# A change to a kernel

A Trainium2 kernel in raw Bass. Each change is traced through the code before it is run; then its result is given, and at the end why.

## The inputs

From the reference program:

~~~python
kernel_name = 'mk_seq_preln_d1_jaxref_r2_230921'
_drawn_inputs = setup_inputs
def setup_inputs(seed: int=0):
    np.random.seed(seed)
    _w = jnp.asarray
    def _L0_attn_setup():
        import jax, jax.numpy as jnp
        from jax import lax
        import numpy as np
        B, S, D, H = (4, 1024, 512, 16)
        HD = D // H
        EPS = 1e-08
        LN_EPS = 1e-05
        key = jax.random.key(seed)
        ks = jax.random.split(key, 8)
        sc = 1.0 / np.sqrt(D)
        return {'x': jax.random.normal(ks[0], (B, S, D), jnp.float32), 'time_mix_r': jnp.full((1, 1, D), 0.5, jnp.float32), 'time_mix_k': jnp.full((1, 1, D), 0.5, jnp.float32), 'time_mix_v': jnp.full((1, 1, D), 0.5, jnp.float32), 'W_r': jax.random.normal(ks[1], (D, D), jnp.float32) * sc, 'W_k': jax.random.normal(ks[2], (D, D), jnp.float32) * sc, 'W_v': jax.random.normal(ks[3], (D, D), jnp.float32) * sc, 'W_o': jax.random.normal(ks[4], (D, D), jnp.float32) * sc, 'time_decay': jax.random.normal(ks[5], (H, HD), jnp.float32) * 0.1 - 5.0, 'time_first': jax.random.normal(ks[6], (H, HD), jnp.float32) * 0.1, 'ln_gamma': jnp.ones((D,), jnp.float32), 'ln_beta': jnp.zeros((D,), jnp.float32)}
    _L0_attn_in = _L0_attn_setup()
    def _L0_ffn_setup():
        import jax, jax.numpy as jnp
        import numpy as np
        D_MODEL = 512
        D_FF = 1408
        N_EXPERTS = 8
        key = jax.random.key(seed)
        k_in, k1, k2, k3 = jax.random.split(key, 4)
        scale = 0.02
        inputs = jax.random.normal(k_in, (4, N_EXPERTS * 1024, D_MODEL), dtype=jnp.float32)
        w1 = jax.random.normal(k1, (N_EXPERTS, D_MODEL, D_FF), dtype=jnp.float32) * scale
        w3 = jax.random.normal(k3, (N_EXPERTS, D_MODEL, D_FF), dtype=jnp.float32) * scale
        w2 = jax.random.normal(k2, (N_EXPERTS, D_FF, D_MODEL), dtype=jnp.float32) * scale
        return {'inputs': inputs, 'w1': w1, 'w3': w3, 'w2': w2}
    _L0_ffn_in = _L0_ffn_setup()
    _d = {'L0_attn_x': _L0_attn_in['x'], 'L0_attn_time_mix_r': _L0_attn_in['time_mix_r'], 'L0_attn_time_mix_k': _L0_attn_in['time_mix_k'], 'L0_attn_time_mix_v': _L0_attn_in['time_mix_v'], 'L0_attn_W_r': _L0_attn_in['W_r'], 'L0_attn_W_k': _L0_attn_in['W_k'], 'L0_attn_W_v': _L0_attn_in['W_v'], 'L0_attn_W_o': _L0_attn_in['W_o'], 'L0_attn_time_decay': _L0_attn_in['time_decay'], 'L0_attn_time_first': _L0_attn_in['time_first'], 'L0_attn_ln_gamma': _L0_attn_in['ln_gamma'], 'L0_attn_ln_beta': _L0_attn_in['ln_beta'], 'L0_ffn_w1': _L0_ffn_in['w1'], 'L0_ffn_w3': _L0_ffn_in['w3'], 'L0_ffn_w2': _L0_ffn_in['w2']}
    _x0 = _d['L0_attn_x']
    _d['L0_attn_x'] = jax.random.normal(jax.random.fold_in(jax.random.key(seed), 1), (4, 2048, 512), dtype=_x0.dtype)
    del _x0
    return _d
def setup_inputs(seed=0):
    import zlib
    import numpy as np
    out = dict(_drawn_inputs(seed))
    spreads = {'L0_attn_time_mix_r': (0.5, 0.2),
     'L0_attn_time_mix_k': (0.5, 0.2),
     'L0_attn_time_mix_v': (0.5, 0.2),
     'L0_attn_ln_gamma': (1.0, 0.2),
     'L0_attn_ln_beta': (0.0, 0.1)}
    factors = {'L0_attn_time_decay': 31.984, 'L0_attn_time_first': 54.661}
    for name, (base, spread) in spreads.items():
        noise = np.random.default_rng([zlib.crc32(name.encode()), seed]).standard_normal(out[name].shape)
        drawn = base * np.exp(spread * noise) if base else spread * noise
        out[name] = jnp.asarray(drawn.astype(out[name].dtype))
    for name, factor in factors.items():
        out[name] = (out[name] * factor).astype(out[name].dtype)
    return out
~~~

## The kernel

This version passes the check below. Parts that the changes do not touch are left out, as marked.

~~~python
from contextlib import ExitStack
import concourse.bass as bass
from concourse import mybir
ALU = mybir.AluOpType
ACT = mybir.ActivationFunctionType
F32 = mybir.dt.float32
F32R = mybir.dt.float32r
P = 128
T = 512
EPS = 1e-8
LN_EPS = 1e-5
LOWEST = -1e38
LOG_EXP = "natural_log_exp_and_others"
KIND_K, KIND_V, KIND_R = range(3)
def known(count):
    return max(count, 0) if isinstance(count, int) else count
FREE = 4
class Step:
    def __init__(self, b, i, per_batch):
        self.b, self.i, self.per_batch = b, i, per_batch
    def nth(self, n, of, ahead=0):
        return self.b * (self.per_batch * of) + ((self.i + ahead) * of + n)
def time_mixing(nc, sem, x, mix_in, wT_in, decay_in, first_in, gamma_in, beta_in, x2):
    B, S, D = x.shape
    C = D // P
# ... lines 26 to 31 stand in the diff
        def psum(name, shape):
            return ctx.enter_context(nc.psum_tensor(name, shape, F32))
        w_hi = sb("w_hi", [P, 4, C, D], F32R)
        w_lo = sb("w_lo", [P, 4, C, D], F32R)
# ... lines 36 to 39 left out
        mixc = sb("mixc", [P, 3, C])
# ... lines 41 to 46 left out
        xin = sb("xin", [P, 2, D])
        bn_x = sb("bn_x", [P, 2, 6])
        mv_x = sb("mv_x", [P, 2, 2])
        ln_x = sb("ln_x", [P, 2])
# ... lines 51 to 57 stand in the diff
        vv = sb("vv", [P, C, T])
        sig = sb("sig", [P, C, T])
        M = sb("M", [P, 2, 1 + T])
        A = sb("A", [P, 2, T])
        E = sb("E", [P, 2, T])
        S_ = sb("S_", [P, 2, 1 + T])
# ... lines 64 to 66 left out
        logm_c = sb("logm_c", [P, C])
        acc_c = sb("acc_c", [P, C])
        rw = sb("rw", [P, C, S])
# ... lines 70 to 74 left out
        var_h = sb("var_h", [P, C])
        ln_h = sb("ln_h", [P, C])
        rstd_h = sb("rstd_h", [P, C])
# ... lines 78 to 95 stand in the diff
            sem, ("xbn", "xstat", "xlog", "xrstd", "xnormed", "x_turned", "shift_kept", "xT_made", "diff_made"))
        (mix_made, hi_made, lo_made, chunk_used, kind_summed, kind_out) = map(
            sem, ("mix_made", "hi_made", "lo_made", "chunk_used", "kind_summed", "kind_out"))
        (start_set, peak_in, peak_made, peak_kept, fade_arg, fade_made, fresh_arg, fresh_made,
         mass_made, mass_kept, log_made, logm_in, logm_made, logm_kept, gap_made) = map(
            sem, ("start_set", "peak_in", "peak_made", "peak_kept", "fade_arg", "fade_made", "fresh_arg", "fresh_made",
                  "mass_made", "mass_kept", "log_made", "logm_in", "logm_made", "logm_kept", "gap_made"))
        (keep_made, add_made, e1_made, e2_made, keep_arg, addv_made, acc_in, acc_made, acc_kept,
         e1_arg, e2_arg, add_arg, den_made, e1a_made, e2v_made, num_made, gated, den_log, den_inv, rw_made, rw_bn) = map(
            sem, ("keep_made", "add_made", "e1_made", "e2_made", "keep_arg", "addv_made", "acc_in", "acc_made", "acc_kept",
                  "e1_arg", "e2_arg", "add_arg", "den_made", "e1a_made", "e2v_made", "num_made", "gated", "den_log", "den_inv",
                  "rw_made", "rw_bn"))
        (chan_stats, head_sum, head_copied, dev_made, dev_sq, dev_sum, head_var, head_log, head_rstd,
         scale_made, shift_mul, shift_made, y_made, yhi_made, ylo_made, out_summed, x2_made) = map(
            sem, ("chan_stats", "head_sum", "head_copied", "dev_made", "dev_sq", "dev_sum", "head_var", "head_log",
                  "head_rstd", "scale_made", "shift_mul", "shift_made", "y_made", "yhi_made", "ylo_made",
                  "out_summed", "x2_made"))
        x_tiles = x.rearrange("b (n p) d -> (b n) p d", p=P)
        x2_tiles = x2.rearrange("(n p) d -> n p d", p=P)
        stage = rw[:, :, 0:D]
        def whole(program, eng):
            program(0, True, True, False)
            with eng.Fori(1, B - 1) as b:
                program(b, True, True, True)
            program(B - 1, True, False, True)
            program(B, False, False, True)
# ... lines 122 to 130 stand in the diff
            with nc.allow_non_contiguous_dma(reason="per-channel vectors, once"):
                for n, m in enumerate(mix_in):
                    sp.dma_start(mixc[:, n, :], m.rearrange("(c p) -> p c", p=P)).then_inc(const_loaded, 16)
                for tile, src in ((decay, decay_in), (bonus, first_in), (gamma, gamma_in), (beta, beta_in)):
                    sp.dma_start(tile[:], src.rearrange("(c p) -> p c", p=P)).then_inc(const_loaded, 16)
            def load_x(s, n, ahead):
                sp.wait_ge(x_turned, known(s.nth(n - 1, TT, ahead)))
                tile = x_tiles[bass.ds(s.b * (NB * TT) + ((s.i + ahead) * TT + n), 1)]
                sp.dma_start(xin[:, n % 2:n % 2 + 1, :], tile.rearrange("o p d -> p o d")).then_inc(x_loaded[n % 2], 16)
            first = Step(0, 0, NB)
            load_x(first, 0, 0)
            load_x(first, 1, 0)
            for n in range(4):
                sp.wait_ge(w_lo_made, C * n)
                sp.dma_start(stage, wT_in[n].rearrange("(c p) d -> p c d", p=P)).then_inc(w_loaded, 16)
                if n == 0:
                    load_x(first, 2, 0)
# ... lines 148 to 155 stand in the diff
                    if here and (more or i < NB - 1):
                        load_x(s, 2, 1)
                        load_x(s, 3, 1)
                    if here and (more or i < NB - 2):
                        load_x(s, 0, 2)
                        load_x(s, 1, 2)
                    if behind:
                        for n in range(TT + 2):
                            if n < TT:
                                sp.wait_ge(x2_made, known(s.nth(n - 1, TT, -NB) + FREE))
                                tile = x_tiles[bass.ds(b * (NB * TT) + ((i - NB) * TT + n), 1)]
                                sp.dma_start(xres[:, n % 2:n % 2 + 1, :],
                                             tile.rearrange("o p d -> p o d")).then_inc(xres_loaded[n % 2], 16)
                            if n >= 2:
# ... lines 170 to 179 stand in the diff
            g_.memset(ident[:], 0.0).then_inc(ident_zero, 1)
            g_.memset(same_head[:], 1.0 / HD).then_inc(ident_zero, 1)
            pool.wait_ge(ident_zero, 2)
            g_.affine_select(out=ident[:], in_=ident[:], compare_op=ALU.not_equal, fill=1.0, base=0,
                             pattern=[[-1, P]], channel_multiplier=1).then_inc(ident_made, 1)
            heads = same_head[:].rearrange("p (h k) -> p h k", k=HD)
            g_.affine_select(out=heads, in_=heads, compare_op=ALU.is_ge, fill=0.0, base=0,
                             pattern=[[-HD, P // HD], [0, HD]], channel_multiplier=1).then_inc(ident_made, 1)
            pool.wait_ge(ident_made, 2)
            g_.affine_select(out=heads, in_=heads, compare_op=ALU.is_ge, fill=0.0, base=HD - 1,
                             pattern=[[HD, P // HD], [0, HD]], channel_multiplier=-1).then_inc(ident_made, 1)
            for n in range(4):
                for c in range(C):
                    pool.wait_ge(w_hi_made, C * n + c + 1)
                    g_.tensor_tensor(w_lo[:, n, c, :], stage[:, c, :], w_hi[:, n, c, :].bitcast(F32),
# ... lines 195 to 201 stand in the diff
                pool.wait_ge(acc_made, known(s.nth(g - 1, C)))
                g_.tensor_tensor(E[:, g % 2, :], kk[:, g, :], M[:, g % 2, 1:], ALU.subtract).then_inc(fresh_arg, 1)
            def log_mass(s, g):
                pool.wait_ge(log_made, known(s.nth(g + 1, C)))
                g_.tensor_tensor(S_[:, g % 2, 1:], M[:, g % 2, 1:], S_[:, g % 2, 1:], ALU.add).then_inc(logm_made, 1)
            def weigh(s, g):
                pool.wait_ge(den_made, known(s.nth(g + 1, C)))
                pool.wait_ge(acc_kept, known(s.nth(g + 1, C)))
# ... lines 210 to 251 stand in the diff
                    mix_low(first, kind, 0, c)
            whole(program, pool)
        @block.tensor
        def _(pe):
            def turn(s, n, ahead=0):
                pe.wait_ge(xnormed, known(s.nth(n + 1, TT, ahead)))
                pe.wait_ge(xT_made, known(s.nth(n - 1, TT, ahead)))
# ... lines 259 to 261 left out
            def project(s, kind, ahead=0):
                for c in range(C):
                    pe.wait_ge(lo_made, known(s.nth(C * kind + c + 1, 3 * C, ahead)))
                    for g in range(C):
                        if c == 0:
                            pe.wait_ge(kind_out, known(s.nth(C * kind + g + 1 - C, 3 * C, ahead)))
                        cols = slice(g * P, (g + 1) * P)
                        hi, lo = w_hi[:, kind, c, cols], w_lo[:, kind, c, cols]
                        pe.matmul(acc_ps[g][:], hi, mix_hi[:, c, :], start=(c == 0), stop=False)
                        pe.matmul(acc_ps[g][:], hi, mix_lo[:, c, :], start=False, stop=False)
                        mm = pe.matmul(acc_ps[g][:], lo, mix_hi[:, c, :], start=False, stop=(c == C - 1))
# ... lines 273 to 276 left out
            def head_sums(b):
                pe.wait_ge(chan_stats, b * 1)
                pe.wait_ge(x2_made, known(Step(b, 0, NB).nth(-1, TT, -NB) + FREE))
                pe.matmul(out_ps[0][:, 0:2 * C], same_head[:], mv_rw[:].rearrange("p a c -> p (a c)"),
                          start=True, stop=True).then_inc(head_sum, 1)
# ... lines 282 to 295 stand in the diff
                mm.then_inc(out_summed, 1)
            def program(b, here, more, behind):
                for i in range(NB):
                    s = Step(b, i, NB)
                    ahead = here and (more or i < NB - 1)
# ... lines 301 to 303 left out
                    if here:
                        project(s, KIND_R)
                    if behind and i == 0:
                        head_sums(b)
# ... lines 308 to 319 stand in the diff
            for n in range(TT):
                turn(first, n)
            pe.wait_ge(w_lo_made, 4 * C)
# ... lines 323 to 326 left out
        def _(act):
            f = nc.scalar.activation
            act.preload_act_table_set(LOG_EXP)
            def copy_turned(s, n, ahead=0):
                act.wait_ge(x_turned, known(s.nth(n + 1, TT, ahead)))
                if n == 0:
                    act.wait_ge(shift_kept, known(s.nth(1, 1, ahead)))
                f(xT[:, :, 1 + n * P:1 + (n + 1) * P], tp_ps[n % 2][:], ACT.Copy).then_inc(xT_made, 1)
# ... lines 335 to 339 left out
            def mix_high(s, kind, ahead, c):
                act.wait_ge(mix_made, known(s.nth(C * kind + c + 1, 3 * C, ahead)))
                if c < C - 1:
# ... lines 343 to 349 stand in the diff
                f(kk[:, g, :], acc_ps[g][:], ACT.Copy).then_inc(kind_out, 1)
            def copy_v(s, g, ahead=0):
                act.wait_ge(kind_summed, known(s.nth(C * KIND_V + g + 1, 3 * C, ahead)))
                act.wait_ge(e2v_made, known(s.nth(g + 1, C, ahead - 1)))
                f(vv[:, g, :], acc_ps[g][:], ACT.Copy).then_inc(kind_out, 1)
            def copy_r(s, g):
                act.wait_ge(kind_summed, known(s.nth(C * KIND_R + g + 1, 3 * C)))
                act.wait_ge(gated, known(s.nth(g + 1, C, -1)))
                f(sig[:, g, :], acc_ps[g][:], ACT.Sigmoid).then_inc(kind_out, 1)
            def fade(s, g):
                act.wait_ge(fade_arg, known(s.nth(g + 1, C)))
                f(A[:, g % 2, :], A[:, g % 2, :], ACT.Exp).then_inc(fade_made, 1)
# ... lines 362 to 364 left out
            def mass_log(s, g):
                act.wait_ge(mass_kept, known(s.nth(g + 1, C)))
                f(S_[:, g % 2, 1:], S_[:, g % 2, 1:], ACT.Ln, bias=eps[:]).then_inc(log_made, 1)
            def gates(s, g):
                j, n = g % 2, known(s.nth(g + 1, C))
                act.wait_ge(logm_kept, n)
                f(S_[:, j, 1:], M[:, j, 0:T], ACT.Relu, bias=bonus[:, g:g + 1], scale=-1.0).then_inc(e1_arg, 1)
                act.wait_ge(keep_arg, n)
                f(A[:, j, :], A[:, j, :], ACT.Exp).then_inc(keep_made, 1)
# ... lines 374 to 377 left out
                f(S_[:, j, 1:], S_[:, j, 1:], ACT.Exp, scale=-1.0).then_inc(e1_made, 1)
                act.wait_ge(e2_arg, n)
                f(M[:, j, 0:T], M[:, j, 0:T], ACT.Exp, scale=-1.0).then_inc(e2_made, 1)
            def inverse(s, g):
                act.wait_ge(den_made, known(s.nth(g + 1, C)))
                f(A[:, g % 2, :], A[:, g % 2, :], ACT.Ln).then_inc(den_log, 1)
                act.wait_ge(den_log, known(s.nth(g + 1, C)))
                f(A[:, g % 2, :], A[:, g % 2, :], ACT.Exp, scale=-1.0).then_inc(den_inv, 1)
            def head_rstds(b):
                act.wait_ge(head_var, b * 1)
# ... lines 388 to 412 stand in the diff
                        if here:
                            mass_log(s, g)
                        if ahead and g < 2:
# ... lines 416 to 437 stand in the diff
                        if here and g == 1:
                            for n in range(C):
                                copy_r(s, n)
# ... lines 441 to 447 left out
            first = Step(0, 0, NB)
            for n in range(4):
                act.wait_ge(w_loaded, 16 * (n + 1))
                for c in range(C):
                    f(w_hi[:, n, c, :], stage[:, c, :], ACT.Copy).then_inc(w_hi_made, 1)
                if n == 0:
                    for pair in range(2):
                        x_rstd(first, pair)
                        copy_turned(first, 2 * pair)
                        copy_turned(first, 2 * pair + 1)
            for c in range(C):
                mix_high(first, KIND_K, 0, c)
            for g in range(C):
                copy_k(first, g)
            for c in range(C):
                mix_high(first, KIND_V, 0, c)
            whole(program, act)
        @block.vector
        def _(dve):
# ... lines 467 to 469 left out
            dve.sem_inc(x2_made, FREE)
            def x_stats(s, pair, ahead=0):
                for n in (2 * pair, 2 * pair + 1):
                    dve.wait_ge(x_loaded[n % 2], known(s.nth(n // 2 + 1, TT // 2, ahead) * 16))
                    v.bn_stats(bn_x[:, n % 2, :], xin[:, n % 2, :]).then_inc(xbn, 1)
                for n in (2 * pair, 2 * pair + 1):
                    dve.wait_ge(xbn, known(s.nth(n + 1, TT, ahead)))
                    dve.sem_inc(passed, 1)
                    ins = v.bn_aggr(mv_x[:, n % 2, :], bn_x[:, n % 2, :])
                ins.then_inc(xstat, 1)
            def x_norm(s, pair, ahead=0):
                dve.wait_ge(xrstd, known(s.nth(pair + 1, 2, ahead)))
                for n in (2 * pair, 2 * pair + 1):
                    v.tensor_scalar(xin[:, n % 2, :], xin[:, n % 2, :], mv_x[:, n % 2, 0:1], rstd_x[:, n % 2:n % 2 + 1],
                                    ALU.subtract, ALU.mult).then_inc(xnormed, 1)
            def keep_shift(s, ahead=0):
                dve.wait_ge(mix_made, known(s.nth(0, 3 * C, ahead)))
                if (s.i + ahead) % NB == 0:
                    v.memset(xT[:, :, 0:1], 0.0).then_inc(shift_kept, 1)
                else:
                    v.tensor_copy(xT[:, :, 0:1], xT[:, :, T:T + 1]).then_inc(shift_kept, 1)
            def difference(s, ahead=0):
                dve.wait_ge(xT_made, known(s.nth(TT, TT, ahead)))
                for c in range(C):
# ... lines 494 to 501 stand in the diff
                    ins = v.memset(tile[:], value)
                ins.then_inc(start_set, 1)
# ... lines 504 to 509 stand in the diff
                v.tensor_copy(M[:, j, 0:1], peak_c[:, g:g + 1]).then_inc(peak_in, 1)
                dve.wait_ge(kind_out, known(s.nth(C * KIND_K + g + 1, 3 * C)))
                v.tensor_tensor_scan(M[:, j, 1:], decay[:, g:g + 1].to_broadcast([P, T]), kk[:, g, :],
                                     peak_c[:, g:g + 1], ALU.add, ALU.max).then_inc(peak_made, 1)
            def fade(s, g):
                j = g % 2
                dve.wait_ge(peak_made, known(s.nth(g + 1, C)))
                dve.wait_ge(rw_made, known(s.nth(g - 1, C)))
                v.scalar_tensor_tensor(A[:, j, :], M[:, j, 0:T], decay[:, g:g + 1], M[:, j, 1:],
                                       ALU.add, ALU.subtract).then_inc(fade_arg, 1)
                v.tensor_copy(peak_c[:, g:g + 1], M[:, j, T:T + 1]).then_inc(peak_kept, 1)
            def mass(s, g):
                j = g % 2
                dve.wait_ge(fresh_made, known(s.nth(g + 1, C)))
                v.tensor_tensor_scan(S_[:, j, 1:], A[:, j, :], E[:, j, :], mass_c[:, g:g + 1],
                                     ALU.mult, ALU.add).then_inc(mass_made, 1)
                v.tensor_copy(S_[:, j, 0:1], logm_c[:, g:g + 1]).then_inc(logm_in, 1)
                dve.wait_ge(mass_made, known(s.nth(g + 1, C)))
                v.tensor_copy(mass_c[:, g:g + 1], S_[:, j, T:T + 1]).then_inc(mass_kept, 1)
            def gap(s, g):
# ... lines 530 to 532 left out
                v.tensor_tensor(M[:, j, 0:T], S_[:, j, 0:T], kk[:, g, :], ALU.subtract).then_inc(gap_made, 1)
                v.tensor_copy(logm_c[:, g:g + 1], S_[:, j, T:T + 1]).then_inc(logm_kept, 1)
                dve.wait_ge(gap_made, known(s.nth(g + 1, C)))
                v.tensor_scalar(A[:, j, :], M[:, j, 0:T], decay[:, g:g + 1], 0.0, ALU.add, ALU.min).then_inc(keep_arg, 1)
                v.tensor_scalar(E[:, j, :], M[:, j, 0:T], decay[:, g:g + 1], 0.0, ALU.add, ALU.max).then_inc(add_arg, 1)
            def add_v(s, g):
# ... lines 539 to 541 left out
                v.tensor_tensor(E[:, j, :], E[:, j, :], vv[:, g, :], ALU.mult).then_inc(addv_made, 1)
            def accumulate(s, g):
# ... lines 544 to 547 left out
                v.tensor_tensor_scan(acc[:, j, 1:], A[:, j, :], E[:, j, :], acc_c[:, g:g + 1],
                                     ALU.mult, ALU.add).then_inc(acc_made, 1)
            def denominator(s, g):
# ... lines 551 to 553 left out
                v.scalar_tensor_tensor(A[:, j, :], M[:, j, 0:T], EPS, S_[:, j, 1:],
                                       ALU.add, ALU.add).then_inc(den_made, 1)
                v.tensor_copy(acc_c[:, g:g + 1], acc[:, j, T:T + 1]).then_inc(acc_kept, 1)
            def numerator(s, g):
                j = g % 2
                dve.wait_ge(e2v_made, known(s.nth(g + 1, C)))
# ... lines 560 to 571 stand in the diff
                dve.sem_inc(passed, 1)
                for g in range(C):
                    ins = v.bn_aggr(mv_rw[:, :, g], bn_rw[:, g].rearrange("p n k -> p (n k)"))
                ins.then_inc(chan_stats, 1)
            def head_deviation(b):
                dve.wait_ge(head_sum, b * 1)
                v.tensor_copy(mv_head[:].rearrange("p a c -> p (a c)"), out_ps[0][:, 0:2 * C]).then_inc(head_copied, 1)
                dve.wait_ge(head_copied, b * 1)
                v.tensor_tensor(dev[:], mv_rw[:, 0, :], mv_head[:, 0, :], ALU.subtract).then_inc(dev_made, 1)
                dve.wait_ge(dev_made, b * 1)
                v.tensor_tensor(dev2[:], dev[:], dev[:], ALU.mult).then_inc(dev_sq, 1)
            def head_variance(b):
                dve.wait_ge(dev_sum, b * 1)
                v.tensor_tensor(var_h[:], out_ps[0][:, 2 * C:3 * C], mv_head[:, 1, :], ALU.add).then_inc(head_var, 1)
            def head_affine(b):
                dve.wait_ge(head_rstd, b * 1)
                v.tensor_tensor(scale_h[:], rstd_h[:], gamma[:], ALU.mult).then_inc(scale_made, 1)
                dve.wait_ge(scale_made, b * 1)
                v.tensor_tensor(mean_s[:], mv_head[:, 0, :], scale_h[:], ALU.mult).then_inc(shift_mul, 1)
                dve.wait_ge(shift_mul, b * 1)
# ... lines 592 to 628 stand in the diff
                        if ahead and g < 2:
                            x_stats(s, g, 1)
                        if here:
# ... lines 632 to 644 stand in the diff
                            head_variance(b)
                        if here:
                            gap(s, g)
                        if behind and g == 1 and i == 0:
                            head_affine(b)
                            normed(s)
                        if mixing:
                            mix(s, kind, by, 3)
                        if ahead and g == 0:
# ... lines 654 to 664 stand in the diff
            v.tensor_scalar(decay[:], neg_decay[:], -1.0, None, ALU.mult)
            v.tensor_scalar(neg_bonus[:], bonus[:], -1.0, None, ALU.mult).then_inc(bonus_neg, 1)
            dve.wait_ge(bonus_neg, 1)
            first = Step(0, 0, NB)
# ... lines 669 to 672 left out
            difference(first)
            for kind in (KIND_K, KIND_V):
                for c in range(C):
                    mix(first, kind, 0, c)
            whole(program, dve)
def feed_forward(nc, sem, x2, w1, w3, w2, out, B, S):
    E, D, F = w1.shape
    C = D // P
    FC = F // P
    CAP = S // E
    N = B * CAP
# ... lines 684 to 686 left out
    R = 3
    LN_AT = (0, 1, 3, 4)
    with ExitStack() as ctx:
        def sb(name, shape, dt=F32):
            return ctx.enter_context(nc.sbuf_tensor(name, shape, dt))
# ... lines 692 to 698 left out
        w2_in = sb("w2_in", [P, 2, D])
        w2_hi = sb("w2_hi", [P, FC, D], F32R)
        w2_lo = sb("w2_lo", [P, FC, D], F32R)
# ... lines 702 to 708 left out
        gated = sb("gated2", [P, 2, T])
# ... lines 710 to 712 left out
        xres = sb("xres2", [P, 2, D])
        xout = sb("xout2", [P, 2, D])
# ... lines 715 to 718 left out
        passed = sem("passed2")
        w13_loaded, w2_loaded, xt_loaded, res_loaded, out_stored = (
            [sem(f"{name}{n}") for n in range(2)]
            for name in ("w13_loaded", "w2_loaded", "xt_loaded", "res_loaded", "out_stored"))
        (id_zero, id_made, eps_made, w13_high, w13_low, w2_high, w2_low) = map(
            sem, ("id_zero", "id_made", "eps_made", "w13_high", "w13_low", "w2_high", "w2_low"))
        (bn_done, stat_done, log_done, rstd_done, norm_done, turned, xT_high, xT_low) = map(
            sem, ("bn_done", "stat_done", "log_done", "rstd_done", "norm_done", "turned", "xT_high", "xT_low"))
        (gate_summed, up_summed, silu_made, hid_made, hid_high, hid_low, down_summed, out_made) = map(
            sem, ("gate_summed", "up_summed", "silu_made", "hid_made", "hid_high", "hid_low", "down_summed", "out_made"))
# ... lines 729 to 745 left out
        def _(sp):
            for stored in out_stored:
                sp.sem_inc(stored, 16 * FREE)
            def load_w13(e, f):
                prev = ring(f, 2)
                e, f = e + f // FC, f % FC
                sp.wait_ge(w13_low, known((e * FC + (prev + 1)) * 2))
                for n, w in enumerate((w1, w3)):
                    src = w.rearrange("e (c p) f -> e p c f", p=P)[bass.ds(e, 1), :, :, f * P:(f + 1) * P]
                    sp.dma_start(w13_in[:, f % 2, n], src.rearrange("o p c f -> (o p) c f")).then_inc(w13_loaded[f % 2], 16)
            def load_w2(e, f):
                prev = ring(f, 2)
                e, f = e + f // FC, f % FC
                sp.wait_ge(w2_low, known(e * FC + (prev + 1)))
                src = w2[bass.ds(e, 1), f * P:(f + 1) * P, :]
                sp.dma_start(w2_in[:, f % 2], src.rearrange("o p d -> (o p) d")).then_inc(w2_loaded[f % 2], 16)
            def load_xt(e, m):
                sp.wait_ge(turned, known(e * NT + (m - 1) * TB))
                sp.dma_start(xt[:, m % 2], tokens(x2, e, m * TB, TB)).then_inc(xt_loaded[m % 2], 16)
# ... lines 765 to 773 left out
            def program(e, more):
# ... lines 775 to 779 left out
                for n in range(NT + 2):
                    if n < NT:
                        sp.wait_ge(out_made, known(e * NT + (n - 1 + FREE)))
                        sp.dma_start(xres[:, n % 2:n % 2 + 1], tokens(x2, e, n)).then_inc(res_loaded[n % 2], 16)
# ... lines 784 to 792 left out
        def _(pool):
            g_ = nc.gpsimd
# ... lines 795 to 816 left out
        def _(pe):
# ... lines 818 to 826 left out
            def products(bank, w, f, cols):
                for c in range(C):
                    hi, lo = w13_hi[:, f % R, w, c, :], w13_lo[:, f % R, w, c, :]
# ... lines 830 to 833 left out
            def gate_up(e):
                pe.wait_ge(xT_low, known(e * NT + NT))
                for f in range(FC):
                    pe.wait_ge(w13_low, known((e * FC + (f + 1)) * 2))
                    for h in range(NH):
                        k = NH * f + h
                        cols = slice(h * T, (h + 1) * T)
# ... lines 841 to 845 left out
            def down(e, n):
# ... lines 847 to 850 left out
                for f in range(FC):
                    hi, lo = hid_hi[:, n % 2, f, :], hid_lo[:, n % 2, f, :]
# ... lines 853 to 923 left out
        def _(dve):
# ... lines 925 to 943 left out
            def turned_low(e, m):
                for n in range(m * TB, (m + 1) * TB):
                    cols = slice(n * P, (n + 1) * P)
# ... lines 947 to 961 left out
            def residual(e, n):
                dve.wait_ge(down_summed, known(e * NT + (n + 1 + FREE)))
                dve.wait_ge(res_loaded[n % 2], known((e * (NT // 2) + (n // 2 + 1)) * 16))
                dve.wait_ge(out_stored[n % 2], known((e * (NT // 2) + (n // 2 + FREE)) * 16))
                v.tensor_tensor(xout[:, n % 2], down_ps[n % 2][:], xres[:, n % 2], ALU.add).then_inc(out_made, 1)
# ... lines 967 to 985 left out
def kernel(**inputs):
# ... lines 987 to 996 left out
    B, S, D = x.shape
    give("x", x)
    for kind in "rkv":
        give("mix_" + kind, np.asarray(inputs["L0_attn_time_mix_" + kind]).reshape(D))
    for kind in "rkvo":
# ... lines 1002 to 1008 left out
    with ExitStack() as ctx:
        def sem(name):
            return ctx.enter_context(nc.semaphore(name))
# ... lines 1012 to 1016 left out
~~~

## The check

Each version is built for the chip and then run in the instruction-level simulator with its race detector on. The run must end, and the outputs must be finite and agree with the reference within bounds. A version can fail by a data race, a semaphore race, a deadlock, NaN or inf, wrong values, a read of memory that it has not written, or a refusal by the build. The simulator fills memory that was never written with NaN and refuses most reads of bytes that still belong to an earlier tile.

## Change 1, to the kernel above

~~~diff
--- before.py
+++ after.py
@@ -26,6 +26,7 @@
     HD = 32
     NB = S // T
     TT = T // P
+    MIX = C - 1
     with ExitStack() as ctx:
         def sb(name, shape, dt=F32):
             return ctx.enter_context(nc.sbuf_tensor(name, shape, dt))
@@ -51,7 +52,7 @@
         rstd_x = sb("rstd_x", [P, 2])
         xT = sb("xT", [P, C, 1 + T])
         xd = sb("xd", [P, C, T])
-        mixed = sb("mixed", [P, 2, T])
+        mixed = sb("mixed", [P, MIX, T])
         mix_hi = sb("mix_hi", [P, C, T], F32R)
         mix_lo = sb("mix_lo", [P, C, T], F32R)
         kk = sb("kk", [P, C, T])
@@ -78,18 +79,19 @@
         scale_h = sb("scale_h", [P, C])
         mean_s = sb("mean_s", [P, C])
         shift_h = sb("shift_h", [P, C])
-        y_hi = sb("y_hi", [P, 2, C, T // 2], F32R)
-        y_lo = sb("y_lo", [P, 2, C, T // 2], F32R)
+        y = sb("y", [P, C, T])
+        y_hi = sb("y_hi", [P, 2, C, P], F32R)
+        y_lo = sb("y_lo", [P, 2, C, P], F32R)
         xres = sb("xres", [P, 2, D])
-        xout = sb("xout", [P, 2, D])
+        xout = sb("xout", [P, 1, D])
         acc_ps = [psum(f"acc_ps{g}", [P, T]) for g in range(C)]
         tp_ps = [psum(f"tp_ps{n}", [P, C, P]) for n in range(2)]
         out_ps = [psum(f"out_ps{n}", [P, D]) for n in range(2)]
         passed = sem("passed")
         const_loaded, w_loaded = sem("const_loaded"), sem("w_loaded")
         acc_start = sem("acc_start")
-        x_loaded, xres_loaded, x2_stored = (
-            [sem(f"{name}{n}") for n in range(2)] for name in ("x_loaded", "xres_loaded", "x2_stored"))
+        x_loaded, xres_loaded = ([sem(f"{name}{n}") for n in range(2)] for name in ("x_loaded", "xres_loaded"))
+        x2_stored = sem("x2_stored")
         (ident_zero, ident_made, w_hi_made, w_lo_made, decay_exp, const_made, bonus_neg) = map(
             sem, ("ident_zero", "ident_made", "w_hi_made", "w_lo_made", "decay_exp", "const_made", "bonus_neg"))
         (xbn, xstat, xlog, xrstd, xnormed, x_turned, shift_kept, xT_made, diff_made) = map(
@@ -122,9 +124,12 @@
         def groups(s, g):
             if g > 0:
                 return s, g - 1
-            if isinstance(s.b, int) and s.b == 0 and s.i == 0:
-                return None, None
             return Step(s.b, s.i - 1, NB), C - 1
+        def gated_in(s, g):
+            return {0: ((Step(s.b, s.i - 1, NB), C - 1),), 1: (), 2: ((s, 0), (s, 1)), 3: ((s, 2),)}[g]
+        def measured_in(s, g):
+            before = Step(s.b, s.i - 1, NB)
+            return {0: ((before, 2),), 1: ((before, 3),), 2: (), 3: ((s, 0), (s, 1))}[g]
         block = ctx.enter_context(nc.Block())
         @block.sync
         def _(sp):
@@ -148,8 +153,7 @@
                     load_x(first, 3, 0)
             load_x(first, 0, 1)
             load_x(first, 1, 1)
-            for stored in x2_stored:
-                sp.sem_inc(stored, 16 * FREE)
+            sp.sem_inc(x2_stored, 16 * FREE)
             def program(b, here, more, behind):
                 for i in range(NB):
                     s = Step(b, i, NB)
@@ -170,10 +174,9 @@
                                 sp.wait_ge(x2_made, known(s.nth(n - 1, TT, -NB) + FREE))
                                 tile = x2_tiles[bass.ds(b * (NB * TT) + ((i - NB) * TT + n - 2), 1)]
                                 sp.dma_start(tile.rearrange("o p d -> p o d"),
-                                             xout[:, n % 2:n % 2 + 1, :]).then_inc(x2_stored[n % 2], 16)
+                                             xout[:]).then_inc(x2_stored, 16)
             whole(program, sp)
-            for stored in x2_stored:
-                sp.wait_ge(stored, 16 * (B * NB * TT // 2 + FREE))
+            sp.wait_ge(x2_stored, 16 * (B * NB * TT + FREE))
         @block.gpsimd
         def _(pool):
             g_ = nc.gpsimd
@@ -195,7 +198,7 @@
                                      ALU.subtract).then_inc(w_lo_made, 1)
             def mix_low(s, kind, ahead, c):
                 pool.wait_ge(hi_made, known(s.nth(C * kind + c + 1, 3 * C, ahead)))
-                g_.tensor_tensor(mix_lo[:, c, :], mixed[:, c % 2, :], mix_hi[:, c, :].bitcast(F32),
+                g_.tensor_tensor(mix_lo[:, c, :], mixed[:, c % MIX, :], mix_hi[:, c, :].bitcast(F32),
                                  ALU.subtract).then_inc(lo_made, 1)
             def fresh_argument(s, g):
                 pool.wait_ge(peak_made, known(s.nth(g + 1, C)))
@@ -210,42 +213,53 @@
                 g_.tensor_tensor(S_[:, g % 2, 1:], S_[:, g % 2, 1:], acc[:, g % 2, 0:T], ALU.mult).then_inc(e1a_made, 1)
                 g_.tensor_tensor(M[:, g % 2, 0:T], M[:, g % 2, 0:T], vv[:, g, :], ALU.mult).then_inc(e2v_made, 1)
             def gate(s, g):
+                rows = slice(s.i % NB * T, (s.i % NB + 1) * T)
                 pool.wait_ge(kind_out, known(s.nth(C * KIND_R + g + 1, 3 * C)))
-                pool.wait_ge(den_inv, known(s.nth(g + 1, C)))
-                g_.tensor_tensor(A[:, g % 2, :], A[:, g % 2, :], sig[:, g, :], ALU.mult).then_inc(gated, 1)
-            def y_low(s):
-                for h in range(2):
-                    pool.wait_ge(yhi_made, known(s.nth(h + 1, 2, -NB)))
-                    g_.tensor_tensor(y_lo[:, h], rw[:, :, s.i * T + h * T // 2:s.i * T + (h + 1) * T // 2],
-                                     y_hi[:, h].bitcast(F32), ALU.subtract).then_inc(ylo_made, 1)
+                pool.wait_ge(rw_made, known(s.nth(g + 1, C)))
+                g_.tensor_tensor(rw[:, g, rows], rw[:, g, rows], sig[:, g, :], ALU.mult).then_inc(gated, 1)
+            def y_low(s, n):
+                pool.wait_ge(yhi_made, known(s.nth(n + 1, TT, -NB)))
+                g_.tensor_tensor(y_lo[:, n % 2], y[:, :, n * P:(n + 1) * P], y_hi[:, n % 2].bitcast(F32),
+                                 ALU.subtract).then_inc(ylo_made, 1)
             def program(b, here, more, behind):
                 for i in range(NB):
                     s = Step(b, i, NB)
                     ahead = here and (more or i < NB - 1)
                     for g in range(C):
                         sb_, gb = groups(s, g)
-                        back = sb_ is not None and (here or (i == 0 and g == 0))
+                        before = behind if i == 0 else here
+                        back = here if g > 0 else before
                         kind, by = {0: (KIND_R, 0), 1: (None, 0), 2: (KIND_K, 1), 3: (KIND_V, 1)}[g]
                         mixing = kind is not None and (ahead if by else here)
+                        gates_now = [pn for pn in gated_in(s, g) if (here if pn[0] is s else before)]
                         if here:
                             fresh_argument(s, g)
+                        if behind and i > 0 and g == 3:
+                            y_low(s, 2)
+                            y_low(s, 3)
+                        if mixing and g != 2:
+                            mix_low(s, kind, by, 0)
+                        for p, n in gates_now[:-1]:
+                            gate(p, n)
                         if back:
                             weigh(sb_, gb)
-                        if mixing:
-                            mix_low(s, kind, by, 0)
                         if here:
                             log_mass(s, g)
                         if mixing:
+                            if g == 2:
+                                mix_low(s, kind, by, 0)
                             mix_low(s, kind, by, 1)
-                        if behind and g == 1 and i == 0:
-                            y_low(s)
-                        if back:
-                            gate(sb_, gb)
+                        if behind and i > 0 and g == 1:
+                            y_low(s, 0)
+                            y_low(s, 1)
+                        for p, n in gates_now[-1:]:
+                            gate(p, n)
                         if mixing:
                             mix_low(s, kind, by, 2)
                             mix_low(s, kind, by, 3)
-                        if behind and g == 0 and i > 0:
-                            y_low(s)
+                        if behind and i == 0 and g >= 2:
+                            y_low(s, 2 * g - 4)
+                            y_low(s, 2 * g - 3)
             first = Step(0, 0, NB)
             for kind in (KIND_K, KIND_V):
                 for c in range(C):
@@ -282,14 +296,12 @@
                 pe.wait_ge(dev_sq, b * 1)
                 pe.matmul(out_ps[0][:, 2 * C:3 * C], same_head[:], dev2[:], start=True, stop=True).then_inc(dev_sum, 1)
             def out_product(s, n):
-                h, t = divmod(n, 2)
                 if n == 0:
                     pe.wait_ge(head_var, s.b * 1)
-                pe.wait_ge(ylo_made, known(s.nth(h + 1, 2, -NB)))
+                pe.wait_ge(ylo_made, known(s.nth(n + 1, TT, -NB)))
                 pe.wait_ge(x2_made, known(s.nth(n - 1, TT, -NB) + FREE))
-                cols = slice(t * P, (t + 1) * P)
                 for g in range(C):
-                    hi, lo = y_hi[:, h, g, cols], y_lo[:, h, g, cols]
+                    hi, lo = y_hi[:, n % 2, g, :], y_lo[:, n % 2, g, :]
                     pe.matmul(out_ps[n % 2][:], hi, w_hi[:, 3, g, :], start=(g == 0), stop=False)
                     pe.matmul(out_ps[n % 2][:], hi, w_lo[:, 3, g, :], start=False, stop=False)
                     mm = pe.matmul(out_ps[n % 2][:], lo, w_hi[:, 3, g, :], start=False, stop=(g == C - 1))
@@ -308,12 +320,22 @@
                     if ahead:
                         turn(s, 2, 1)
                         turn(s, 3, 1)
-                    if behind:
-                        for n in range(TT):
-                            out_product(s, n)
+                    if behind and i > 0:
+                        out_product(s, 0)
+                        out_product(s, 1)
                     if ahead:
                         project(s, KIND_K, 1)
+                    if behind and i == 0:
+                        out_product(s, 0)
+                        out_product(s, 1)
+                    if behind and i > 0:
+                        out_product(s, 2)
+                        out_product(s, 3)
+                    if ahead:
                         project(s, KIND_V, 1)
+                    if behind and i == 0:
+                        out_product(s, 2)
+                        out_product(s, 3)
             first = Step(0, 0, NB)
             pe.sem_inc(out_summed, FREE)
             pe.wait_ge(ident_made, 3)
@@ -343,7 +365,7 @@
                     act.wait_ge(chunk_used, known(s.nth((C - 1) * (kind - 1) + c + 1, 3 * (C - 1), ahead)))
                 else:
                     act.wait_ge(kind_summed, known(s.nth(C * kind, 3 * C, ahead)))
-                f(mix_hi[:, c, :], mixed[:, c % 2, :], ACT.Copy).then_inc(hi_made, 1)
+                f(mix_hi[:, c, :], mixed[:, c % MIX, :], ACT.Copy).then_inc(hi_made, 1)
             def copy_k(s, g, ahead=0):
                 act.wait_ge(kind_summed, known(s.nth(C * KIND_K + g + 1, 3 * C, ahead)))
                 act.wait_ge(gap_made, known(s.nth(g + 1, C, ahead - 1)))
@@ -388,25 +410,24 @@
                 f(ln_h[:], var_h[:], ACT.Ln, bias=ln_eps[:]).then_inc(head_log, 1)
                 act.wait_ge(head_log, b * 1)
                 f(rstd_h[:], ln_h[:], ACT.Exp, scale=-0.5).then_inc(head_rstd, 1)
-            def y_high(s):
+            def y_high(s, n):
                 act.wait_ge(y_made, known(s.nth(C, C, -NB)))
-                for h in range(2):
-                    act.wait_ge(out_summed, known(s.nth(2 * h + 2, TT, -NB - 1) + FREE))
-                    f(y_hi[:, h], rw[:, :, s.i * T + h * T // 2:s.i * T + (h + 1) * T // 2],
-                      ACT.Copy).then_inc(yhi_made, 1)
+                act.wait_ge(out_summed, known(s.nth(n - 1, TT, -NB) + FREE))
+                f(y_hi[:, n % 2], y[:, :, n * P:(n + 1) * P], ACT.Copy).then_inc(yhi_made, 1)
             def program(b, here, more, behind):
                 for i in range(NB):
                     s = Step(b, i, NB)
                     ahead = here and (more or i < NB - 1)
                     for g in range(C):
                         sb_, gb = groups(s, g)
-                        back = sb_ is not None and (here or (i == 0 and g == 0))
+                        before = behind if i == 0 else here
+                        back = here if g > 0 else before
                         kind, by = {0: (KIND_R, 0), 1: (None, 0), 2: (KIND_K, 1), 3: (KIND_V, 1)}[g]
                         mixing = kind is not None and (ahead if by else here)
                         if here:
                             fade(s, g)
                             fresh(s, g)
-                        if mixing:
+                        if mixing and g != 2:
                             mix_high(s, kind, by, 0)
                         if back:
                             inverse(sb_, gb)
@@ -416,22 +437,24 @@
                             x_rstd(s, g, 1)
                         if behind and g == 1 and i == 0:
                             head_rstds(b)
-                            y_high(s)
-                        if behind and g == 0 and i > 0:
-                            y_high(s)
+                        if behind and (i, g) == (0, 2) or behind and i > 0 and g == 0:
+                            y_high(s, 0)
+                            y_high(s, 1)
                         if mixing:
+                            if g == 2:
+                                mix_high(s, kind, by, 0)
                             mix_high(s, kind, by, 1)
                             mix_high(s, kind, by, 2)
-                        if ahead and g == 1:
-                            copy_turned(s, 0, 1)
-                            copy_turned(s, 1, 1)
                         if here:
                             gates(s, g)
+                        if behind and (i, g) == (0, 3) or behind and i > 0 and g == 2:
+                            y_high(s, 2)
+                            y_high(s, 3)
                         if mixing:
                             mix_high(s, kind, by, 3)
-                        if ahead and g == 1:
-                            copy_turned(s, 2, 1)
-                            copy_turned(s, 3, 1)
+                        if ahead and g < 2:
+                            copy_turned(s, 2 * g, 1)
+                            copy_turned(s, 2 * g + 1, 1)
                         if here and g == 0:
                             for n in range(C):
                                 copy_v(s, n)
@@ -494,8 +517,9 @@
                     v.tensor_tensor(xd[:, c, :], xT[:, c, 1:], xT[:, c, 0:T], ALU.subtract).then_inc(diff_made, 1)
             def mix(s, kind, ahead, c):
                 dve.wait_ge(diff_made, known(s.nth(c + 1, C, ahead)))
-                dve.wait_ge(lo_made, known(s.nth(C * kind + c - 1, 3 * C, ahead)))
-                v.scalar_tensor_tensor(mixed[:, c % 2, :], xd[:, c, :], mixc[:, kind, c:c + 1], xT[:, c, 0:T],
+                if c % MIX == 0:
+                    dve.wait_ge(lo_made, known(s.nth(C * kind + c // MIX, 3 * C, ahead)))
+                v.scalar_tensor_tensor(mixed[:, c % MIX, :], xd[:, c, :], mixc[:, kind, c:c + 1], xT[:, c, 0:T],
                                        ALU.mult, ALU.add).then_inc(mix_made, 1)
             def start_front():
                 for tile, value in ((peak_c, LOWEST), (logm_c, LOWEST), (mass_c, 1.0)):
@@ -504,6 +528,7 @@
             def peak(s, g):
                 j = g % 2
                 if s.i == 0 and g == 0:
+                    dve.wait_ge(logm_kept, known(s.nth(0, C)))
                     start_front()
                     dve.wait_ge(start_set, s.b + 1)
                 dve.wait_ge(num_made, known(s.nth(g - 1, C)))
@@ -560,12 +585,13 @@
                 v.tensor_tensor(S_[:, j, 1:], S_[:, j, 1:], M[:, j, 0:T], ALU.add).then_inc(num_made, 1)
             def result(s, g):
                 j, rows = g % 2, slice(s.i % NB * T, (s.i % NB + 1) * T)
+                dve.wait_ge(den_inv, known(s.nth(g + 1, C)))
+                dve.wait_ge(num_made, known(s.nth(g + 1, C)))
+                dve.wait_ge(y_made, known(s.nth(g + 1, C, -NB)))
+                v.tensor_tensor(rw[:, g, rows], S_[:, j, 1:], A[:, j, :], ALU.mult).then_inc(rw_made, 1)
+            def measure(s, g):
+                rows = slice(s.i % NB * T, (s.i % NB + 1) * T)
                 dve.wait_ge(gated, known(s.nth(g + 1, C)))
-                dve.wait_ge(num_made, known(s.nth(g + 1, C)))
-                if g == 0:
-                    dve.wait_ge(ylo_made, known(s.nth(2, 2, -NB)))
-                v.tensor_tensor(rw[:, g, rows], S_[:, j, 1:], A[:, j, :], ALU.mult).then_inc(rw_made, 1)
-                dve.wait_ge(rw_made, known(s.nth(g + 1, C)))
                 v.bn_stats(bn_rw[:, g, s.i % NB, :], rw[:, g, rows]).then_inc(rw_bn, 1)
             def channel_stats(b):
                 dve.wait_ge(rw_bn, b * (NB * C))
@@ -592,37 +618,39 @@
                 v.tensor_tensor(shift_h[:], beta[:], mean_s[:], ALU.subtract).then_inc(shift_made, 1)
                 dve.wait_ge(shift_made, b * 1)
             def normed(s):
+                dve.wait_ge(ylo_made, known(s.nth(TT, TT, -NB - 1)))
                 for g in range(C):
-                    part = rw[:, g, s.i * T:(s.i + 1) * T]
-                    v.tensor_scalar(part, part, scale_h[:, g:g + 1], shift_h[:, g:g + 1],
+                    v.tensor_scalar(y[:, g, :], rw[:, g, s.i * T:(s.i + 1) * T], scale_h[:, g:g + 1], shift_h[:, g:g + 1],
                                     ALU.mult, ALU.add).then_inc(y_made, 1)
             def residual(s, n):
                 dve.wait_ge(xres_loaded[n % 2], known(s.nth(n // 2 + 1, TT // 2, -NB) * 16))
-                dve.wait_ge(x2_stored[n % 2], known((s.nth(n // 2, TT // 2, -NB) + FREE) * 16))
+                dve.wait_ge(x2_stored, known((s.nth(n, TT, -NB) + FREE) * 16))
                 dve.wait_ge(out_summed, known(s.nth(n + 1, TT, -NB) + FREE))
-                v.tensor_tensor(xout[:, n % 2, :], out_ps[n % 2][:], xres[:, n % 2, :], ALU.add).then_inc(x2_made, 1)
+                v.tensor_tensor(xout[:, 0, :], out_ps[n % 2][:], xres[:, n % 2, :], ALU.add).then_inc(x2_made, 1)
             def program(b, here, more, behind):
                 for i in range(NB):
                     s = Step(b, i, NB)
                     ahead = here and (more or i < NB - 1)
                     for g in range(C):
                         sb_, gb = groups(s, g)
-                        back = sb_ is not None and (here or (i == 0 and g == 0))
+                        before = behind if i == 0 else here
+                        back = here if g > 0 else before
                         kind, by = {0: (KIND_R, 0), 1: (None, 0), 2: (KIND_K, 1), 3: (KIND_V, 1)}[g]
                         mixing = kind is not None and (ahead if by else here)
-                        if behind and g == 0 and i > 0:
-                            normed(s)
                         if here:
                             peak(s, g)
                         if back:
                             add_v(sb_, gb)
                         if here:
                             fade(s, g)
+                        for p, n in measured_in(s, g):
+                            if (here if p is s else before):
+                                measure(p, n)
+                        if behind and g == 1 and i == 0:
+                            channel_stats(b)
                         if back:
                             accumulate(sb_, gb)
-                        if ahead and g == 2:
-                            difference(s, 1)
-                        if mixing:
+                        if mixing and g != 2:
                             mix(s, kind, by, 0)
                         if back:
                             denominator(sb_, gb)
@@ -632,13 +660,22 @@
                             mass(s, g)
                         if behind and g == 1 and i == 0:
                             head_deviation(b)
+                        if behind and g == 0 and i > 0:
+                            normed(s)
+                        if ahead and g == 2:
+                            difference(s, 1)
+                            mix(s, kind, by, 0)
                         if mixing:
                             mix(s, kind, by, 1)
                             mix(s, kind, by, 2)
                         if ahead and g < 2:
                             x_norm(s, g, 1)
-                        if behind and g >= 2:
+                        if behind and i > 0 and g >= 2:
                             residual(s, 2 * g - 4)
+                        if behind and (i, g) == (0, 3):
+                            residual(s, 0)
+                        if behind and (i, g) == (1, 0):
+                            residual(Step(b, 0, NB), 2)
                         if back:
                             numerator(sb_, gb)
                         if behind and g == 1 and i == 0:
@@ -654,11 +691,13 @@
                             keep_shift(s, 1)
                         if back:
                             result(sb_, gb)
-                        if behind and g >= 2:
+                        if behind and i > 0 and g >= 2:
                             residual(s, 2 * g - 3)
+                        if behind and (i, g) == (0, 3):
+                            residual(s, 1)
+                        if behind and (i, g) == (1, 0):
+                            residual(Step(b, 0, NB), 3)
                         if i == 0 and g == 0:
-                            if behind:
-                                channel_stats(b)
                             v.memset(acc_c[:], 0.0).then_inc(acc_start, 1)
                             dve.wait_ge(acc_start, b + 1)
             dve.wait_ge(decay_exp, 1)
~~~

### Trace

1. The hunks in order; by the inputs B=4, S=2048, D=512, so C=4, NB=4, TT=4, and MIX=3.
 - `mixed` goes from 2 to 3 slots.
 - New `y`; `y_hi`/`y_lo` go to 128 columns per slot; `xout` goes to one slot; `x2_stored` becomes one semaphore.
 - `groups` loses its None; `gated_in` and `measured_in` are added.
 - SP: single-semaphore stores.
 - Pool: `mix_low` slot; `gate` now multiplies `rw`; `y_low` per tile; new order.
 - PE: `out_product` reads slot n%2; its place around the projections moves.
 - ACT: `y_high` per tile; `copy_turned` moves to g=0 and g=1; mix K chunk 0 moves.
 - DVE: `mix` wait, `peak` wait, `result`/`measure` split, `normed` into `y`, `residual`, new order.

2. Space per partition: `mixed` +2048, `y` +8192, `y_hi` and `y_lo` −4096 each, `xout` −2048. The net is 0 bytes, so space is unchanged.

3. `mixed`. Chunks 0 and 3 share slot 0. At c=0 the wait is `lo_made` ≥ C*kind, so every low of the preceding kind is complete; that frees slots 1 and 2 also. At c=3 it is C*kind+1, so chunk 0 of this kind is consumed. `mix_low` follows `hi_made`, so ACT's read is covered too. Prologue: V chunk 0 waits for 4, which Pool supplies from K. The slots hold.

4. `groups` at b=0, i=0, g=0 returns Step(0,-1). Is it used? `before = behind` is False there, so no. At b=4, `back` is True only for (0,0), since `here` is False. `gates_now` tests `pn[0] is s`, and the tuple holds the same object. Gate 3 of batch 3 runs at (4,0,0); measures 2 and 3 run at (4,0,0) and (4,0,1). Nothing is dropped or doubled.

5. The split of `result`. The removed wait on `gated` had implied `den_inv`; now `result` waits `den_inv` directly, then `num_made`. `gate` waits `rw_made` g+1 and the R `kind_out`; `measure` waits `gated`. For `rw` reuse, `result` waits `y_made` nth(g+1,C,-NB): for step (1,0), group 0 that is 1, and `normed` for that chunk ran earlier in (0,1). For Step(1,-1), group 3, the value is 16−20+4=0. `rw` also aliases `stage`; does losing `gated` expose Pool's weight read? `numerator` waits `e2v_made`, posted by Pool's `weigh` after all `w_lo` work, and `result` follows it.

6. Slot A: DVE's `fade` waits `rw_made` g−1, meaning group g−2's result is done. Pool no longer touches A. `sig` is rewritten only after `gated` of the step before.

7. Statistics: `channel_stats(b)` wants `rw_bn` = 16b. Measure 3 of the last step is issued just before it at (0,1); this batch's measures start at (0,3). The count is exact. `acc_c`'s memset lost `channel_stats` as a neighbour; does it collide with the copy in `denominator(3)`? `numerator(3)` intervenes and waits `e2v_made`, which Pool posts after waiting `acc_kept`. That orders it. The `logm_c` memset gets its own `logm_kept` wait.

8. `y`, `y_hi`, `y_lo`. `normed` waits `ylo_made` nth(4,4,-5): at b=1, i=0 it is 0; at i=1 it is 4. `y_high(n)` waits `out_summed` n−1: n=2 needs product 0, n=0 needs the preceding step's product 2, which are the last users of those slots. `y_low` waits `yhi_made`, so `y_lo` has the same guard. `out_product(n)` waits `ylo_made` n+1. Shapes are [128,4,128] throughout, all in SBUF for Pool.

9. `xout`. `residual(n)` waits all n earlier stores; SP stores tile n only after `x2_made` shows residual n. Only one store is therefore in flight, so the single semaphore cannot be met by a mixture of two DMAs, the hazard the Trainium skill's DMA page describes. Final wait: 64 tiles plus FREE, matching.

10. Deadlock, steady i>0. DVE g0: mass, `normed`, mixes. ACT g0: `mass_log`, `x_rstd`, `y_high(0,1)`. Pool g1: `y_low(0,1)`. PE: products 0 and 1 before project K. ACT g2: `y_high(2,3)` needs products 0 and 1 only. Pool g3: `y_low(2,3)`. Residuals 0 and 1 fall in DVE g2, 2 and 3 in g3; product 2 needs residual 0, product 3 residual 1. No edge points backward.

11. Deadlock, i=0. `y_high(0,1)` at ACT g2 follows `normed` of DVE g1. `y_low(0,1)` closes Pool g2; products 0 and 1 follow project K; residuals 0 and 1 sit in DVE g3. `y_high(2,3)` is in ACT g3, `y_low(2,3)` closes Pool g3, products 2 and 3 follow project V, residuals 2 and 3 sit in (1,0). Does SP stall there? It stays in step 0's store loop until residual 3 at (1,0); then it loads tiles 2 and 3 for `x_stats` of (1,1). Tiles 0 and 1, needed at (1,0), were loaded ahead in step 0. `y_high(1)` at (1,0) needs product 3, hence project V, which needs `copy_k`; its call lies in left-out lines.

12. Deadlock around the gates. Pool g3 blocks in gate 2 until DVE's result 2 at the end of g3. Before it DVE runs `mix` 3, which needs only low 0, issued before the gate. With two slots low 1 would have been needed; low 1 is also before it. Pool g2 gates 0 and 1 need `copy_r`, at ACT's end of g1, and results 0 and 1 of DVE g1 and g2. Pool g0's gate 3 needs DVE's result at the end of g0, which waits for nothing later on Pool.

13. `copy_turned` at g0 needs turns 0 and 1, and `shift_kept`, which DVE posts after mix 3 of R. Project R waits for `copy_v`, after `copy_turned` on ACT. Turns 0 and 1 on PE must thus precede project R; the three left-out lines before it probably hold them, though they are not shown. Overwriting `xT` is guarded: `keep_shift` waits all of this step's mixes.

14. PSUM: product 0 waits `head_var`, after DVE read `out_ps[0]`; `head_sums` waits the residual of the last even tile. Product n waits residual n−2. No collision of PE and DVE remains.

15. Forecast: no fault found. The riskiest new access is `result` overwriting `rw`, closed by `dve.wait_ge(y_made, known(s.nth(g + 1, C, -NB)))`; the remaining risk is a deadlock through the unseen places of `copy_k` and the early turns.

Verdict before the run: it passes the check (chance of passing: 80 in 100).

### Result

The version passed the check.

## Why change 1 passed

A near version failed with a data race:

~~~text
RaceCondition: Single-core race (core 0)
WRITE(logm_c) without proper synchronization with prior op WRITE(logm_c) which is DVE instruction #440, but this WRITE is only synchronized with DVE instructions through #439.
Prior Instruction I-8398 : DVE TensorCopy out=[dt.float32@logm_c_set+3:[[4, 128], [1, 1]]] in=[dt.float32@S__set+1025:[[1026, 128], [1, 1]]]  update:S[logm_kept]++1
Current Instruction I-8415 : DVE Memset out=[dt.float32@logm_c_set:[[4, 128], [1, 4]]] mode=Const constant=4271273625 
~~~

From that version to this one:

~~~diff
--- before.py
+++ after.py
@@ -529,4 +529,5 @@
                 j = g % 2
                 if s.i == 0 and g == 0:
+                    dve.wait_ge(logm_kept, known(s.nth(0, C)))
                     start_front()
                     dve.wait_ge(start_set, s.b + 1)
~~~

The place that could most easily have broken is the batch boundary. `start_front()` rewrites `logm_c`, and the last `gap` of the batch before wrote column 3 through `v.tensor_copy(logm_c[:, g:g + 1], S_[:, j, T:T + 1]).then_inc(logm_kept, 1)`.

In the kernel before change 1, `result` waited on its own `rw_made` before its `bn_stats`. In slot g=3 that result is issued after `gap(s, 3)` on the same engine, so the wait likely covered the copy. Change 1 removes it: `measure` waits `gated` and is issued elsewhere.

What is left is the `gap_made` wait inside `gap`. It covers the subtraction issued just before the copy. That fits the message: the Memset of `logm_c_set` is "only synchronized with DVE instructions through #439", and the TensorCopy that posts `logm_kept` is #440.

The added `dve.wait_ge(logm_kept, known(s.nth(0, C)))` asks for 16b, which is every copy of the batches before. The `peak_c` and `mass_c` copies are issued before that `gap_made` producer, so they need no new wait.

The rule comes from the message: a later Vector write of the same bytes as an earlier Vector write, even though both are on the same engine, needs a wait or an explicit drain between them that covers the earlier write. The Trainium skill shows stale reads between unsynchronised Vector instructions, but does not measure this write pair. The near version on a chip is not run.

The trace in hindsight. Step 7 decided it: "The `logm_c` memset gets its own `logm_kept` wait". That is the line whose absence failed, but it got one sentence. The trace did not say that the `rw_made` wait, which likely covered this copy, was removed; step 5 lists only the removed wait on `gated`. Step 15 named the `rw` overwrite as riskiest instead.

The recounts agree: zero net bytes, 16b for `rw_bn`, 0 and 4 for `ylo_made`, 64 stores. 

Steps 11 and 13 rested on left-out lines, for `copy_k` and the early turns; the pass settles both doubts for the simulator.

To carry over. When a change removes or moves a wait on an engine's own semaphore, list the earlier writes of that engine which the wait also covered, here the carry copy that a memset rewrites at the next batch, and find the wait that covers each now.
